# A change to a kernel

A Trainium2 kernel in raw Bass. Each change is traced through the code before it is run; then its result is given, and at the end why.

## The inputs

The reference program's inputs, by name, type and shape:

~~~text
x: float32 [8, 64, 512]
ctx_1024: float32 [8, 1601, 256]
L0_xattn_Wq: float32 [512, 2048]
L0_xattn_Wk: float32 [256, 2048]
L0_xattn_Wv: float32 [256, 2048]
L0_xattn_Wo: float32 [2048, 512]
L0_xattn_gq: float32 [128]
L0_xattn_gk: float32 [128]
L0_attn_w_attn: float32 [512, 1536]
L0_attn_b_attn: float32 [1536]
L0_attn_w_proj: float32 [512, 512]
L0_attn_b_proj: float32 [512]
L0_ffn_w_gate_up: float32 [4096, 512]
L0_ffn_w_proj: float32 [512, 2048]
~~~

## The kernel

This version passes the check below. Parts that the changes do not touch are left out, as marked.

~~~python
from contextlib import ExitStack
import concourse.bass as bass
import numpy as np
from concourse import mybir
F32 = mybir.dt.float32
F32R = mybir.dt.float32r
BF16 = mybir.dt.bfloat16
ALU = mybir.AluOpType
ACT = mybir.ActivationFunctionType
AX_X = mybir.AxisListType.X
P = 128
BANK = 512
KIB = 1024
class Region:
    def __init__(self, nc, start, end):
        self.nc, self.at, self.end = nc, start, end
    def take(self, name, shape, dt=F32):
        size = int(np.prod(shape[1:])) * mybir.dt.size(dt)
        size = -(-size // 32) * 32
        assert self.at + size <= self.end, (name, self.at, size, self.end)
        t = self.nc.alloc_sbuf_tensor_at(name, shape, dt, offset=self.at)
        self.at += size
        return t
class Engine:
    def __init__(self, done):
        self.done, self.count, self.items, self.waited = done, 0, [], {}
    def wait(self, *marks):
        for mark in marks:
            if mark is None:
                continue
            sem, value, key = mark
            if self.waited.get(key, 0) < value:
                self.waited[key] = value
                self.items.append(lambda e, s=sem, v=value: e.wait_ge(s, v))
    def do(self, emit):
        self.count += 1
        self.items.append(lambda e: emit(e).then_inc(self.done, 1))
        return (self.done, self.count, id(self.done))
    def quiet(self, emit):
        self.items.append(emit)
    def dma(self, chan, out, in_, **kw):
        chan.count += 16
        self.items.append(lambda e: e.dma_start(out, in_, **kw).then_inc(chan.sem, 16))
        return (chan.sem, chan.count, id(chan.sem))
    def last(self):
        return (self.done, self.count, id(self.done)) if self.count else None
class Channel:
    def __init__(self, sem):
        self.sem, self.count = sem, 0
    def last(self):
        return (self.sem, self.count, id(self.sem)) if self.count else None
def perceiver_block(nc, x, ctx, ctxT, wq, wk, wkT, wv, wo, gq, gk, w_attn, b_qk, b_v, w_proj, b_proj,
                    wguT, wpT, out):
    B, TQ, DM = x.shape
    TK, CD = ctx.shape[1], ctx.shape[2]
    HD = gq.shape[0]
    H = wq.shape[1] // HD
    NT = B * TQ
    MT = NT // P
    KD = DM // P
    KC = CD // P
    HQ = H * TQ
    GH = BANK // HD
    NG = H // GH
    TT = -(-TK // P)
    SH = 16
    SD = DM // SH
# ... lines 68 to 73 stand in the diff
    assert HD == P and HQ == 2 * BANK and TQ * B == BANK and DM == BANK
    with ExitStack() as whole:
        def sem(name):
            return whole.enter_context(nc.semaphore(name))
        PE, DVE, ACTE, POOL, SP = (Engine(sem(f"s_{n}")) for n in ("pe", "dve", "act", "pool", "sp"))
        engines = (PE, DVE, ACTE, POOL)
        channels = []
        def chans(name, n):
            c = [Channel(sem(f"c_{name}{i}")) for i in range(n)]
            channels.extend(c)
            return c
        def everything():
            return [m for m in [e.last() for e in engines] + [c.last() for c in channels] if m]
        def take_over(*who):
            marks = everything()
            for e in who:
                e.wait(*marks)
        ps = whole.enter_context(nc.psum_tensor("ps", [P, 8 * BANK], F32))
        def bank(i, n=1):
            return ps[:, i * BANK:(i + n) * BANK]
        bank_free = [[] for _ in range(8)]
        qk_dram = nc.dram_tensor("qk_scratch", [B, P, KC * HQ], F32, kind="Internal").ap()
        pc_dram = nc.dram_tensor("pc_scratch", [B, P, KC * HQ], F32, kind="Internal").ap()
        tern_dram = nc.dram_tensor("ternary_scratch", [P, 3 * NJ, 4, BANK], BF16, kind="Internal").ap()
        base = -(-nc.sbuf_base // 32) * 32
        lasting_end, keys_end, top = base + 10 * KIB, base + 66 * KIB, nc.sbuf_top // 32 * 32
        lasting = Region(nc, base, lasting_end)
        ident = lasting.take("ident", [P, P])
        neg_half = lasting.take("neg_half", [P, 16])
        resid = lasting.take("resid", [P, MT, DM])
# ... lines 104 to 108 left out
        stat = lasting.take("stat", [P, MT, 8])
# ... lines 110 to 114 left out
        m_half = POOL.do(lambda e: e.memset(neg_half[:], -0.5))
        POOL.wait(m_id0)
        m_ident = POOL.do(lambda e: e.affine_select(
            out=ident[:], in_=ident[:], compare_op=ALU.not_equal, fill=1.0, base=0,
            pattern=[[-1, P]], channel_multiplier=1))
# ... lines 120 to 127 left out
        def passes3(dst, l_hi, l_lo, r_hi, r_lo, first, last):
            PE.quiet(lambda e: e.matmul(dst, l_hi, r_hi, start=first, stop=False))
            PE.quiet(lambda e: e.matmul(dst, l_hi, r_lo, start=False, stop=False))
            return PE.do(lambda e: e.matmul(dst, l_lo, r_hi, start=False, stop=last))
        def split_hi(src, hi, ready):
            ACTE.wait(*ready)
            return ACTE.do(lambda e: e.copy(hi, src))
        def split_lo(src, hi, lo, m_hi, ready):
            DVE.wait(m_hi, *ready)
            return DVE.do(lambda e: e.tensor_tensor(lo, src, hi.bitcast(F32), ALU.subtract))
        def split(src, hi, lo, ready):
            m_hi = split_hi(src, hi, ready)
            return [m_hi, split_lo(src, hi, lo, m_hi, ready)]
        def copy_on(eng, dst, src):
            if eng is ACTE:
                return eng.do(lambda e: e.copy(dst, src))
            return eng.do(lambda e: e.tensor_copy(dst, src))
        def rsqrt_mean(dst, sums, scale, eps, ready):
            n = dst.shape[-1]
            DVE.wait(*ready)
            m = DVE.do(lambda e: e.tensor_scalar(dst, sums, scale, eps, ALU.mult, ALU.add))
            POOL.wait(m, m_half)
            return POOL.do(lambda e: e.tensor_tensor(dst, dst, neg_half[:, 0:n], ALU.pow))
        def row_stats(m, ready):
            DVE.wait(*ready)
            a = DVE.do(lambda e: e.bn_stats(stat[:, m, 0:6], resid[:, m, :]))
            DVE.wait(a)
# ... lines 155 to 172 stand in the diff
                PE.wait(a, m_ident, *bank_free[bk])
                for k in range(KD):
                    t = PE.do(lambda e, k=k: e.transpose(
# ... lines 176 to 193 stand in the diff
        cT_raw = keys.take("cT_raw", [P, 3, KC, P])
        cT_hi = keys.take("cT_hi", [P, 2, KC, P], F32R)
        cT_lo = keys.take("cT_lo", [P, 2, KC, P], F32R)
        sq = keys.take("sq", [P, NG, BANK])
        k_rstd = keys.take("k_rstd", [P, 2, H])
        fq_raw = keys.take("fq_raw", [P, KC, HQ])
        work = Region(nc, keys_end, top)
        xT_hi = work.take("xT_hi", [P, KD, NT], F32R)
        xT_lo = work.take("xT_lo", [P, KD, NT], F32R)
        q_n = work.take("q_n", [P, 2, BANK])
        wq_raw = work.take("wq_raw", [P, 2, KD, BANK])
        wq_hi = work.take("wq_hi", [P, 2, KD, BANK], F32R)
        wq_lo = work.take("wq_lo", [P, 2, KD, BANK], F32R)
# ... lines 207 to 221 left out
        def load_group(g):
            SP.wait(*[m for ms in wq_split.get(g - 2, []) for m in ms])
# ... lines 224 to 233 left out
        def wk_piece(i):
            return i // NG, slice(i % NG * BANK, (i % NG + 1) * BANK)
        def load_wk(i):
            k, cols = wk_piece(i)
            SP.wait(*(wk_split[i - 2] if i >= 2 else []))
            wk_in[i] = SP.dma(c_wk[i % 2], wk_raw[:, i % 2], wk_v[:, k, cols])
        def split_wk(i):
            k, cols = wk_piece(i)
            wk_split.append(split(wk_raw[:, i % 2], wk_hi[:, k, cols], wk_lo[:, k, cols], [wk_in[i]]))
        load_group(0)
        load_wkT(0)
        SP.wait(c_x[MT].last())
        gains_in = SP.dma(c_x[MT], gk_col[:], gk.rearrange("(d a) -> d a", a=1))
# ... lines 247 to 253 stand in the diff
        for k in range(KD):
            split_wq(0, k)
        NQT = NG * MT
        Q_BANKS, T_BANKS, F_BANKS = (7, 0, 1), (2, 3), (4, 5, 6)
        q_summed, q_r, q_normed, q_turned = {}, {}, {}, {}
        qT_ready = {g: [] for g in range(NG)}
# ... lines 260 to 262 left out
        def q_matmul(n):
            g, m = divmod(n, MT)
            bk = Q_BANKS[n % 3]
            cols = slice(m * P, (m + 1) * P)
            PE.wait(*xT_ready[m], *bank_free[bk])
# ... lines 268 to 289 left out
        def q_turn(n):
            tb = T_BANKS[n % 2]
            PE.wait(q_normed[n], *bank_free[tb])
# ... lines 293 to 296 left out
        def q_store(n):
            g, m = divmod(n, MT)
            tb = T_BANKS[n % 2]
            src = bank(tb).rearrange("p (h t) -> p h t", h=GH)
# ... lines 301 to 309 left out
        def fold(g, c):
# ... lines 311 to 313 left out
            for h in range(GH):
                fb = F_BANKS[nf % 3]
                nf += 1
                PE.wait(*bank_free[fb])
                done = passes3(bank(fb), wkT_hi[:, h, c * P:(c + 1) * P], wkT_lo[:, h, c * P:(c + 1) * P],
                               qT_hi[:, g % 2, h], qT_lo[:, g % 2, h], True, True)
                eng = DVE if h == 0 else ACTE
                eng.wait(done, folded_out[c], first_kept[c])
# ... lines 322 to 324 left out
            cols = slice(g * GH * TQ, (g + 1) * GH * TQ)
# ... lines 326 to 367 left out
        LAG_AV = TT + 3
        tiles = [(b, t, min(P, TK - t * P)) for b in range(B) for t in range(TT)]
        work = Region(nc, keys_end, top)
# ... lines 371 to 390 left out
        pc_out = work.take("pc_out", [P, KC, HQ])
        c_fq, c_cT, c_cn = chans("fq", 1), chans("cT", 3), chans("cn", 3)
        c_pc = chans("pc", 1)
        c_w, c_tern = chans("w", 1), chans("tern", 1)
        S_BANK, AV_BANK = 2, 4
# ... lines 396 to 398 left out
        cT_split, cn_split = {}, {}
# ... lines 400 to 406 left out
        evacuated, pc_stored, diag_ready, scaled_out = {}, {}, {}, {}
        SUB_ON_POOL = ()
# ... lines 409 to 412 left out
        def load_cn(s):
            b, t, n = tiles[s]
            SP.wait(*cn_split.get(s - 3, []))
            cn_in[s] = SP.dma(c_cn[s % 3], cn_raw[0:n, s % 3, :], ctx[b, t * P:t * P + n, :])
# ... lines 417 to 420 left out
        def split_cn(s):
            b, t, n = tiles[s]
            cn_split[s] = split(cn_raw[0:n, s % 3], cn_hi[0:n, s % 2], cn_lo[0:n, s % 2],
                                [cn_in[s], cn_used.get(s - 2)])
        def load_fq(b):
            SP.wait(*[m for ms in fq_split.get(b - 1, []) for m in ms])
            fq_in[b] = SP.dma(c_fq[0], fq_raw[:], qk_dram[b].rearrange("p (k n) -> p k n", k=KC))
        def split_fq(b):
            ready = [fq_in[b], fq_used[b - 1]] if b else first_kept
            fq_split[b] = [split(fq_raw[:, k], fq_hi[:, k], fq_lo[:, k], ready) for k in range(KC)]
        N = len(tiles)
        def ring_slot(s):
            return ring[0:tiles[s][2], s % RING]
        def key_bank(s, g):
            b, t, n = tiles[s]
            kb, cols, i = g % 2, slice(g * BANK, (g + 1) * BANK), s % 2
# ... lines 437 to 455 left out
        def key_rstd(s, sums):
# ... lines 457 to 460 left out
            POOL.wait(a, m_half)
            r_ready[s] = POOL.do(lambda e: e.tensor_tensor(rs, rs, neg_half[0:n, 0:H], ALU.pow))
        def scores(s):
            b, t, n = tiles[s]
            i = s % 2
            PE.wait(*[m for ms in fq_split[b] for m in ms], s_scaled.get(s - 1))
# ... lines 467 to 497 left out
        def subtract_max(u):
            b, t, n = tiles[u]
            eng = POOL if t in SUB_ON_POOL else DVE
            eng.wait(max_ready[b], s_scaled[u], maxed[u])
# ... lines 502 to 510 left out
        def numerator_lo(u):
            n = tiles[u][2]
            DVE.wait(exped[u], *p_ready[u], p_used.get(u - 2))
            p_ready[u].append(DVE.do(lambda e: e.tensor_tensor(
                p_lo[0:n, u % 2], ring_slot(u), p_hi[0:n, u % 2].bitcast(F32), ALU.subtract)))
            slot_free[u] = slot_free.get(u, []) + p_ready[u]
# ... lines 517 to 543 left out
        def spread_reciprocals(b):
# ... lines 545 to 550 left out
            for half in range(2):
# ... lines 552 to 554 left out
                copied.append(a)
            return copied[2:]
        def normalise_context(b):
            DVE.wait(*spread_reciprocals(b), *evacuated[b])
            a = DVE.do(lambda e: e.tensor_tensor(
                pc_out[:], pc_out[:], recip[:].unsqueeze(1).broadcast_to([P, KC, HQ]), ALU.mult))
            scaled_out[b] = a
            SP.wait(a)
            pc_stored[b] = SP.dma(c_pc[0], pc_dram[b].rearrange("p (k n) -> p k n", k=KC), pc_out[:])
# ... lines 564 to 579 stand in the diff
            if t == 0:
                PE.wait(*evacuated.get(b - 1, []))
            for half in range(2):
                cc = slice(c2 * P, (c2 + 1) * P)
                hh = slice(half * BANK, (half + 1) * BANK)
                dst = bank(AV_BANK + c2 * 2 + half)
                done = passes3(dst, cn_hi[0:n, v % 2, cc], cn_lo[0:n, v % 2, cc],
# ... lines 587 to 589 left out
        def evacuate(v):
            b = tiles[v][0]
            evacuated[b] = []
            for c2, eng in ((0, ACTE), (1, DVE)):
                eng.wait(p_used[v], pc_stored.get(b - 1))
                src = bank(AV_BANK + 2 * c2, 2)
# ... lines 596 to 600 left out
        pieces = []
# ... lines 602 to 609 left out
        def ternary_load(i):
            SP.wait(tern.get("abs"), tern.get("sgn"))
            tern["in"] = SP.dma(c_w[0], w_raw[:], pieces[i][0])
# ... lines 613 to 643 left out
        NH3 = 3
        value_work = Region(nc, keys_end, top)
        wv_hi = value_work.take("wv_hi", [P, NH3, KC, HD], F32R)
        wv_lo = value_work.take("wv_lo", [P, NH3, KC, HD], F32R)
        wo_hi = value_work.take("wo_hi", [P, NH3, DM], F32R)
        wo_lo = value_work.take("wo_lo", [P, NH3, DM], F32R)
# ... lines 650 to 652 left out
        v_used, wo_used, pc_split, wv_split, wo_split = {}, {}, {}, {}, {}
        wv_in, wo_in, pc_in = {}, {}, {}
        def load_v_weights(g):
            heads = range((g - 2) * GH, (g - 1) * GH) if g >= 2 else ()
            SP.wait(*[m for h in heads for m in wv_split[h] + wo_split[h]])
            wv_in[g] = SP.dma(c_wv[g % 2], wv_raw[:, g % 2], wv_v[:, :, g * BANK:(g + 1) * BANK])
            wo_in[g] = SP.dma(c_wo[g % 2], wo_raw[:, g % 2], wo_v[:, g * GH:(g + 1) * GH, :])
        def split_head_weights(head):
            g, h, i = head // GH, head % GH, head % NH3
            wv_split[head] = split(wv_raw[:, g % 2, :, h * HD:(h + 1) * HD], wv_hi[:, i], wv_lo[:, i],
                                   [wv_in[g], v_used.get(head - NH3)])
            wo_split[head] = split(wo_raw[:, g % 2, h], wo_hi[:, i], wo_lo[:, i],
                                   [wo_in[g], wo_used.get(head - NH3)])
        def group_cols(g, c2):
            return slice(c2 * HQ + g * GH * TQ, c2 * HQ + (g + 1) * GH * TQ)
        def load_pc(g, b0, b1, channels2, queue):
            heads = range((g - 2) * GH, (g - 1) * GH) if g >= 2 else ()
            queue.wait(*[m for h in heads for m in pc_split[h]], pc_stored[b1 - 1])
            for c2 in range(KC):
                pc_in.setdefault(g, []).append(queue.dma(
                    channels2[c2], pc_raw[g % 2][:, b0:b1, c2, :],
                    pc_dram[b0:b1, :, group_cols(g, c2)].rearrange("b p n -> p b n")))
        load_cT(0)
# ... lines 676 to 681 stand in the diff
            key, num, av = s < N, 0 <= u < N, 0 <= v < N
            if key and s + 3 < N:
# ... lines 684 to 694 stand in the diff
                track_max(s - 1)
            sums = []
            sq_done = []
# ... lines 698 to 704 stand in the diff
                if key:
                    sums.append(key_sum(s, g, sq_done[g]))
                if g == 1 and 1 <= s - 1 < N and tiles[s - 1][1] != TT - 1:
# ... lines 708 to 713 stand in the diff
                tile_maxima(tiles[s - 1][0])
            if num:
                numerator_hi(u)
                track_sum(u)
            if piece is not None:
                ternary_groups(piece)
            if s == 0:
                for c in range(KC):
                    fold(NG - 1, c)
                stage1_marks = everything()
            if s == 1:
                for eng in (DVE, ACTE, POOL, SP):
                    eng.wait(*stage1_marks)
                PE.wait(*[m for ms in bank_free[2:] for m in ms])
# ... lines 728 to 730 left out
                ternary_load(0)
                scores(0)
                scale_scores(0)
                split_cT(2)
# ... lines 735 to 741 stand in the diff
                keys_over = [s_done[N - 1], r_ready[N - 1], s_scaled[N - 1], maxed[N - 1], *sq_free2[NG - 1],
                             *[m for ms in fq_split[B - 1] for m in ms], cT_in[N - 1], tern["out"], tern["stored"]]
                SP.wait(*keys_over)
                load_v_weights(0)
                load_v_weights(1)
            if s == N + 1:
                for eng in (DVE, ACTE):
                    eng.wait(*keys_over)
                for head in range(NH3):
                    split_head_weights(head)
            if ahead and tiles[u][1] == TT - 1:
# ... lines 753 to 755 left out
            if av:
# ... lines 757 to 763 left out
                if v == N - 1:
                    denominators(b)
                weighted_context(v, 1)
                if last_tile and b < B - 1:
                    denominators(b)
                    evacuate(v)
            if key and s + 1 < N and tiles[s + 1][1] == 0:
                split_fq(tiles[s + 1][0])
                if tiles[s + 1][0] + 1 < B:
                    load_fq(tiles[s + 1][0] + 1)
            if piece is not None:
                ternary_round(piece)
# ... lines 776 to 786 stand in the diff
        oT_lo = value_work.take("oT_lo", [P, 2, NT], F32R)
        attn_end = keys_end + 102 * KIB
        assert value_work.at <= attn_end
        attn_weights = Region(nc, attn_end, top)
        wa_hi = attn_weights.take("wa_hi", [P, 2, KD, BANK], F32R)
# ... lines 792 to 797 stand in the diff
            pc_split[head] = []
            for k in range(KC):
                pc_split[head] += split(pc_raw[g % 2][:, :, k, qs], pc_hi[:, i, k], pc_lo[:, i, k],
                                        [*pc_in[g], v_used.get(head - NH3)])
        av_out = pc_scaled
        V_BANKS, O_BANK = (0, 1), 4
        v_bank_free = [k_free[0], k_free[1]]
        v_done, o_split, o_scaled = {}, {}, {}
        def value_head(head):
            i, bk = head % NH3, V_BANKS[head % 2]
            PE.wait(*wv_split[head], *pc_split[head], *v_bank_free[head % 2])
            for k in range(KC):
                done = passes3(bank(bk), wv_hi[:, i, k], wv_lo[:, i, k],
                               pc_hi[:, i, k].rearrange("p b q -> p (b q)"), pc_lo[:, i, k].rearrange("p b q -> p (b q)"),
                               k == 0, k == KC - 1)
            v_used[head] = v_done[head] = done
        def store_head(head):
# ... lines 815 to 829 stand in the diff
        w_src = [wa_v[:, :, 0:BANK], wa_v[:, :, BANK:2 * BANK], wa_v[:, :, 2 * BANK:3 * BANK], wpr_v]
        c_wa = chans("wa", 2)
        wa_in, wa_split, wa_used = {}, {}, {}
        def load_wa(n, dst, ready):
            SP.wait(*ready)
            wa_in[n] = (SP.dma(c_wa[n % 2], dst, w_src[n]), dst)
        def split_wa(n, k):
# ... lines 837 to 849 stand in the diff
                if head + 2 >= NH3:
                    split_head_weights(head + 2)
                split_head(head + 2)
            g, h = divmod(head + 2, GH)
            if h == GH - 1 and head + 2 < H and g + 2 < NG:
                load_v_weights(g + 2)
                load_pc(g + 2, 0, B, c_g[2 * (g % 2):2 * (g % 2) + 2], SP)
            if head == 3 * GH - 1:
                load_wa(0, pc_raw0[:].rearrange("p b k n -> p (b k n)").rearrange("p (k n) -> p k n", k=8)[:, 0:KD],
                        [m for h2 in range(2 * GH, 3 * GH) for m in pc_split[h2]])
                load_wa(1, pc_raw0[:].rearrange("p b k n -> p (b k n)").rearrange("p (k n) -> p k n", k=8)[:, KD:2 * KD], [])
            if head >= 3 * GH + 1 and head < H:
                for n in range(2):
# ... lines 863 to 923 stand in the diff
        for idx, (m0, j) in enumerate([(m0, j) for m0 in range(0, MT, 2) for j in qk_order]):
            n, jj = j // PW, j % PW
            toks = slice(m0 * P, (m0 + 2) * P)
            bk = (0, 1, 4, 5)[idx % 4]
            PE.wait(*y_ready[m0], *y_ready[m0 + 1], *[m for ms in wa_split[n] for m in ms], *bank_free[bk])
            for k in range(KD):
                ws = slice(jj * P, (jj + 1) * P)
                done = passes3(bank(bk)[:, 0:2 * P], wa_hi[:, n, k, ws], wa_lo[:, n, k, ws],
                               yT_hi[:, k, toks], yT_lo[:, k, toks], k == 0, k == KD - 1)
            wa_used[n] = done
            DVE.wait(done, b_in[0])
            a = DVE.do(lambda e, j=j, bk=bk, toks=toks: e.tensor_scalar(
# ... lines 936 to 942 left out
        def values(m):
            bk = 6 + m % 2
            PE.wait(*y_ready[m], *[x for ms in wa_split[2] for x in ms], *bank_free[bk])
            cols = slice(m * P, (m + 1) * P)
# ... lines 947 to 949 left out
            DVE.wait(done, b_in[1])
# ... lines 951 to 953 left out
        def causal_scores(m):
            for r in range(4):
                PE.wait(qk_ready[m], *bank_free[r])
            for j in range(HPB):
                for r in range(4):
                    rows = slice(r * SD, (r + 1) * SD)
                    for half in range(2):
                        tk = slice(m * P + half * TQ, m * P + (half + 1) * TQ)
                        dst = ps[half * TQ:(half + 1) * TQ, r * BANK + j * TQ:r * BANK + (j + 1) * TQ]
                        done = PE.do(lambda e, dst=dst, rows=rows, j=j, tk=tk: e.matmul(
                            dst, qkT[rows, j, tk], qkT[rows, NQK // 2 + j, tk], start=True, stop=True))
            i = m % 2
            DVE.wait(done, m_mask, *sc_used.get(m - 2, []))
            parts = []
            for r in range(4):
                parts.append(DVE.do(lambda e, r=r: e.scalar_tensor_tensor(
                    out=sc[:, i].rearrange("p (j r) k -> p r j k", r=4)[:, r],
                    in0=bank(r)[:, 0:HPB * TQ].rearrange("p (j k) -> p j k", j=HPB),
                    scalar=float(SD) ** -0.5,
                    in1=mask[:].unsqueeze(1).broadcast_to([P, HPB, TQ]), op0=ALU.mult, op1=ALU.add)))
                bank_free[r] = [parts[-1]]
            DVE.wait(*parts)
            a = DVE.do(lambda e: e.tensor_reduce(mx[:, i], sc[:, i], AX_X, ALU.max))
            DVE.wait(a)
# ... lines 978 to 983 stand in the diff
        def causal_probs(m):
            i = m % 2
            DVE.wait(a_done[m])
            a = DVE.do(lambda e: e.tensor_reduce(rs4[:, i], sc[:, i], AX_X, ALU.add))
            DVE.wait(a)
            a = DVE.do(lambda e: e.reciprocal(rs4[:, i], rs4[:, i]))
            pd_done[m] = []
            for half, eng in ((0, DVE), (1, POOL)):
                hp = slice(half * TQ, (half + 1) * TQ)
                eng.wait(a, *diag_used[m - 2], POOL.last() if eng is POOL else None)
                pd_done[m].append(eng.do(lambda e, hp=hp: e.tensor_tensor(
                    p_diag[hp, i, :, hp], sc[hp, i], rs4[hp, i].unsqueeze(2).broadcast_to([TQ, SH, TQ]), ALU.mult)))
            sc_used[m] = pd_done[m]
        def attend(m):
            copied = {}
            diag_used[m] = []
            for step in range(5):
                if step < 4:
                    g, tb = step, 4 + step % 2
                    PE.wait(*pd_done[m], m_ident, *bank_free[tb])
# ... lines 1004 to 1010 left out
                if step >= 1:
                    g = step - 1
                    PE.wait(copied[g], v_ready[m], *(bank_free[6] if g == 0 else []))
# ... lines 1014 to 1021 left out
        def store_attended(m):
            cols, done = slice(m * P, (m + 1) * P), attended[m]
            aT_ready[m] = split(bank(6).rearrange("p (k t) -> p k t", k=KD), aT_hi[:, :, cols], aT_lo[:, :, cols],
                                [done])
            bank_free[6] = aT_ready[m]
        def add_bias(m):
            POOL.wait(*stats_done, b_in[2])
            return POOL.do(lambda e: e.tensor_tensor(resid[:, m, :], resid[:, m, :], bias_o[:], ALU.add))
        def output(m):
            cols = slice(m * P, (m + 1) * P)
            bk = 7
            PE.wait(*aT_ready[m], *[x for ms in wa_split[3] for x in ms], *bank_free[bk])
            for k in range(KD):
                done = passes3(bank(bk), aT_hi[:, k, cols], aT_lo[:, k, cols], wa_hi[:, 1, k], wa_lo[:, 1, k],
                               k == 0, k == KD - 1)
            DVE.wait(done, biased[m])
# ... lines 1038 to 1044 stand in the diff
        stats = []
        values(0)
        values(1)
        causal_scores(0)
        causal_exp(0)
        values(2)
        causal_probs(0)
        values(3)
        causal_scores(1)
# ... lines 1054 to 1077 stand in the diff
        hT_lo = work.take("hT_lo", [P, 2, BANK], F32R)
# ... lines 1079 to 1102 stand in the diff
        g_banks, u_banks = (0, 6), (1, 7)
        def down(f, marks):
            PE.wait(*marks, *wide[3 * (f // 4) + 2])
            for m in range(MT):
                cols = slice(m * P, (m + 1) * P)
                dst, w = bank(2 + m), wt[:, 3 * (f // 4) + 2, f % 4]
                PE.wait(*(bank_free[2 + m] if f == 0 else []))
                PE.quiet(lambda e, dst=dst, w=w, cols=cols: e.matmul(
                    dst, hT_hi[:, f % 2, cols], w, start=f == 0, stop=False))
                d = PE.do(lambda e, dst=dst, w=w, cols=cols: e.matmul(
                    dst, hT_lo[:, f % 2, cols], w, start=False, stop=f == FT - 1))
                if f == FT - 1:
                    down_done[m] = d
# ... lines 1116 to 1138 stand in the diff
            bank_free[ub] = [a]
            mk = split(hT[:, f % 2], hT_hi[:, f % 2], hT_lo[:, f % 2], [a])
            ACTE.wait(*sq5_free[f % 2])
            q = ACTE.do(lambda e, f=f: e.activation(h_sq[:, f % 2], hT[:, f % 2], ACT.Square))
            POOL.wait(q, sq_m)
            if f == 0:
                sq_m = POOL.do(lambda e: e.tensor_scalar(sq_sum[:], h_sq[:, 0], 1.0, 0.0, ALU.mult, ALU.add))
            else:
                sq_m = POOL.do(lambda e, f=f: e.tensor_tensor(sq_sum[:], sq_sum[:], h_sq[:, f % 2], ALU.add))
            sq5_free[f % 2] = [sq_m]
            if fc == 0:
                wide[3 * j + 2] = widen(3 * j + 2, (DVE, POOL, ACTE, POOL))
# ... lines 1151 to 1157 left out
        PE.wait(sq_m, m_ones_col, *bank_free[7])
# ... lines 1159 to 1171 left out
        SP.wait(*everything())
# ... lines 1173 to 1212 left out
~~~

## The check

Each version is built for the chip and then run in the instruction-level simulator with its race detector on. The run must end, and the outputs must be finite and agree with the reference within bounds. A version can fail by a data race, a semaphore race, a deadlock, NaN or inf, wrong values, a read of memory that it has not written, or a refusal by the build. The simulator fills memory that was never written with NaN and refuses most reads of bytes that still belong to an earlier tile.

## Change 1, to the kernel above

~~~diff
--- before.py
+++ after.py
@@ -68,6 +68,7 @@
     FF = wpT.shape[0]
     FT = FF // P
     NJ = FF // BANK
+    NQK = 2 * DM // P
     GROUP = 64
     LN_EPS = 1e-5
     FFN_EPS = float(np.finfo(np.float32).eps)
@@ -155,18 +156,15 @@
             a = DVE.do(lambda e: e.bn_aggr(stat[:, m, 6:8], stat[:, m, 0:6]))
             DVE.wait(a)
             return DVE.do(lambda e: e.tensor_scalar(stat[:, m, 7:8], stat[:, m, 7:8], LN_EPS, None, ALU.add))
-        def normalise_T(stats, hiT, loT, banks, normed):
-            inverse_root = []
-            for m in range(MT):
-                POOL.wait(m_half, stats[m])
-                inverse_root.append(POOL.do(lambda e, m=m: e.tensor_tensor(
-                    stat[:, m, 7:8], stat[:, m, 7:8], neg_half[:, 0:1], ALU.pow)))
+        def layer_norm(hiT, loT, banks, normed):
             nb = normed.shape[1]
             readers = [[] for _ in range(nb)]
-            done, turned = [], {}
-            def norm(m):
+            turned, ready = {}, {}
+            def turn(m, stats):
+                POOL.wait(m_half, stats, POOL.last())
+                r = POOL.do(lambda e: e.tensor_tensor(stat[:, m, 7:8], stat[:, m, 7:8], neg_half[:, 0:1], ALU.pow))
                 nrm = normed[:, m % nb, :]
-                DVE.wait(inverse_root[m], *readers[m % nb])
+                DVE.wait(r, *readers[m % nb])
                 a = DVE.do(lambda e: e.tensor_scalar(
                     nrm, resid[:, m, :], stat[:, m, 6:7], stat[:, m, 7:8], ALU.subtract, ALU.mult))
                 bk = banks[m % len(banks)]
@@ -176,18 +174,12 @@
                         bank(bk)[:, k * P:(k + 1) * P], nrm[:, k * P:(k + 1) * P], ident[:]))
                 readers[m % nb] = [t]
                 turned[m] = t
-                return bk
-            def store(m, bk):
+            def store(m):
+                bk = banks[m % len(banks)]
                 src = bank(bk).rearrange("p (k t) -> p k t", k=KD)
-                marks = split(src, hiT[:, :, m * P:(m + 1) * P], loT[:, :, m * P:(m + 1) * P], [turned[m]])
-                bank_free[bk] = marks
-                done.append(marks)
-            bk = norm(0)
-            for m in range(MT):
-                nxt = norm(m + 1) if m + 1 < MT else None
-                store(m, bk)
-                bk = nxt
-            return done
+                ready[m] = split(src, hiT[:, :, m * P:(m + 1) * P], loT[:, :, m * P:(m + 1) * P], [turned[m]])
+                bank_free[bk] = ready[m]
+            return turn, store, ready
         keys = Region(nc, lasting_end, keys_end)
         wk_hi = keys.take("wk_hi", [P, KC, H * HD], F32R)
         wk_lo = keys.take("wk_lo", [P, KC, H * HD], F32R)
@@ -247,7 +239,12 @@
         load_group(1)
         load_wkT(1)
         stats = [row_stats(m, [x_in[m]]) for m in range(MT)]
-        xT_ready = normalise_T(stats, xT_hi, xT_lo, [0, 1], q_n)
+        x_turn, x_store, xT_ready = layer_norm(xT_hi, xT_lo, [0, 1], q_n)
+        for m in range(MT + 1):
+            if m < MT:
+                x_turn(m, stats[m])
+            if m >= 1:
+                x_store(m - 1)
         DVE.wait(gains_in)
         m_gain = DVE.do(lambda e: e.scalar_tensor_tensor(
             out=gain[:], in0=gain[:], scalar=float(HD) ** -0.5, in1=gk_col[:], op0=ALU.mult, op1=ALU.mult))
@@ -564,16 +561,15 @@
         def normalise_last():
             b, width = B - 1, GH * TQ
             DVE.wait(*spread_reciprocals(b), p_used[N - 1], pc_stored[b - 1], *keys_over)
-            marks = []
-            for g in range(NG):
+            def scale(g):
                 cols = slice(g * width, (g + 1) * width)
                 dst = pc_raw[g][:, b] if g < 2 else pc_out[:, :, cols]
-                marks.append(DVE.do(lambda e, dst=dst, cols=cols: e.tensor_tensor(
+                pc_scaled.append(DVE.do(lambda e: e.tensor_tensor(
                     dst, bank(AV_BANK, 4).rearrange("p (c n) -> p c n", c=KC)[:, :, cols],
                     recip[:, cols].unsqueeze(1).broadcast_to([P, KC, width]), ALU.mult)))
                 if g < 2:
-                    pc_in[g].append(marks[-1])
-            return marks
+                    pc_in[g].append(pc_scaled[-1])
+            return scale
         def weighted_context(v, c2):
             b, t, n = tiles[v]
             PE.wait(*p_ready[v], *cn_split[v])
@@ -676,6 +672,7 @@
         load_cT(1)
         load_cT(2)
         split_cT(0)
+        piece_slots = [s for s in range(2, N) if s < LAG_AV or tiles[s][1] in (1, 4, 6, 8, 10)][:len(pieces)]
         next_piece = 0
         for s in range(N + LAG_AV):
             u, v = s - LAG_P, s - LAG_AV
@@ -684,11 +681,12 @@
                 load_cT(s + 3)
             if 0 <= u + 2 < N:
                 load_cn(u + 2)
-            piece = next_piece if s % 2 == 0 and s >= 2 and next_piece < len(pieces) else None
-            if s >= 2 and s % 2 == 1 and next_piece < len(pieces):
-                ternary_load(next_piece)
+            piece = next_piece if s in piece_slots else None
             if 1 <= s - 1 < N:
                 scale_scores(s - 1)
+            if av and v not in cn_split:
+                numerator_lo(v)
+                split_cn(v)
             if num and u not in subbed:
                 subtract_max(u)
             if 0 <= s - 1 < N and tiles[s - 1][1] == TT - 1:
@@ -698,7 +696,7 @@
             for g in range(NG):
                 if key:
                     sq_done.append(key_square(s, g, key_bank(s, g)))
-                if g == 1 and num:
+                if g == NG - 1 and num:
                     exponential(u)
                 if g == 0 and s + 1 < N and s != 1:
                     split_cT(s + 1)
@@ -708,6 +706,8 @@
                     track_max(s - 1)
                 if g == 2 and piece is not None:
                     ternary_abs(piece)
+                    if piece + 1 < len(pieces):
+                        ternary_load(piece + 1)
             if key:
                 key_rstd(s, sums)
             if 0 <= s - 1 < N and tiles[s - 1][1] == TT - 1:
@@ -735,7 +735,7 @@
             ahead = not key and num and u + 1 < N
             if ahead and tiles[u][1] < TT - 1:
                 subtract_max(u + 1)
-            if num:
+            if num and not key:
                 numerator_lo(u)
                 split_cn(u)
             if s == N:
@@ -776,11 +776,8 @@
                 next_piece += 1
         assert next_piece == len(pieces)
         loop_over = everything()
-        pc_scaled = normalise_last()
-        SP.wait(*pc_scaled)
-        pc_stored[B - 1] = SP.dma(
-            c_pc[0], pc_dram[B - 1].rearrange("p (k n) -> p k n", k=KC)[:, :, 2 * GH * TQ:],
-            pc_out[:, :, 2 * GH * TQ:])
+        pc_scaled = []
+        scale_last = normalise_last()
         pc_hi = value_work.take("pc_hi", [P, NH3, KC, B, TQ], F32R)
         pc_lo = value_work.take("pc_lo", [P, NH3, KC, B, TQ], F32R)
         oT_hi = value_work.take("oT_hi", [P, 2, NT], F32R)
@@ -792,6 +789,45 @@
         wa_lo = attn_weights.take("wa_lo", [P, 2, KD, BANK], F32R)
         for eng in (DVE, ACTE, POOL):
             eng.wait(*loop_over)
+        work = Region(nc, keys_end, attn_end)
+        yT_hi = work.take("yT_hi", [P, KD, NT], F32R)
+        yT_lo = work.take("yT_lo", [P, KD, NT], F32R)
+        qkT_at = work.at
+        qkT = work.take("qkT", [P, NQK, NT])
+        v_nat = work.take("v_nat", [P, MT, DM])
+        aT_hi = work.take("aT_hi", [P, KD, NT], F32R)
+        aT_lo = work.take("aT_lo", [P, KD, NT], F32R)
+        assert value_work.at <= work.at
+        bias_v = work.take("bias_v", [P, DM])
+        bias_o = work.take("bias_o", [P, DM])
+        bias_qk = work.take("bias_qk", [P, NQK])
+        mask = work.take("mask", [P, TQ])
+        mask_b = work.take("mask_b", [P, TQ])
+        sc = work.take("sc", [P, 2, SH, TQ])
+        mx = work.take("mx", [P, 2, SH])
+        rs4 = work.take("rs4", [P, 2, SH])
+        p_diag = work.take("p_diag", [P, 2, SH, P])
+        pT = work.take("pT", [P, 4, BANK])
+        wa_raw3 = work.take("wa_raw3", [P, KD, BANK])
+        normed = attn_weights.take("normed", [P, 2, DM])
+        c_b4 = chans("b4", 3)
+        SP.wait(*loop_over)
+        b_in = [
+            SP.dma(c_b4[0], bias_qk[:], b_qk),
+            SP.dma(c_b4[1], bias_v[:], b_v.partition_broadcast(P)),
+            SP.dma(c_b4[2], bias_o[:], b_proj.partition_broadcast(P)),
+        ]
+        NEG = -1.0e30
+        z1 = POOL.do(lambda e: e.memset(mask[:], 0.0))
+        z2 = POOL.do(lambda e: e.memset(mask_b[:], 0.0))
+        z3 = POOL.do(lambda e: e.memset(p_diag[:], 0.0))
+        POOL.wait(z1, z2)
+        z1 = POOL.do(lambda e: e.affine_select(out=mask[:], in_=mask[:], compare_op=ALU.is_ge, fill=NEG, base=0,
+                                               pattern=[[-1, TQ]], channel_multiplier=1))
+        z2 = POOL.do(lambda e: e.affine_select(out=mask_b[:], in_=mask_b[:], compare_op=ALU.is_ge, fill=NEG,
+                                               base=-TQ, pattern=[[-1, TQ]], channel_multiplier=1))
+        DVE.wait(z1, z2)
+        m_mask = DVE.do(lambda e: e.tensor_copy(mask[TQ:P], mask_b[TQ:P]))
         def split_head(head):
             g, h, i = head // GH, head % GH, head % NH3
             qs = slice(h * TQ, (h + 1) * TQ)
@@ -815,15 +851,17 @@
             i, bk = head % 2, V_BANKS[head % 2]
             o_split[head] = split(bank(bk), oT_hi[:, i], oT_lo[:, i], [v_done[head], wo_used.get(head - 2)])
             v_bank_free[i] = o_split[head]
-        def project_head(head):
-            i, j = head % 2, head % NH3
-            PE.wait(*o_split[head], *wo_split[head], *(av_out if head == 0 else []))
+        def project_heads(heads):
             done = []
             for m in range(MT):
                 cols = slice(m * P, (m + 1) * P)
-                done.append(passes3(bank(O_BANK + m), oT_hi[:, i, cols], oT_lo[:, i, cols], wo_hi[:, j], wo_lo[:, j],
-                                    head == 0, head == H - 1))
-            wo_used[head] = done[-1]
+                for head in heads:
+                    i, j = head % 2, head % NH3
+                    PE.wait(*o_split[head], *wo_split[head], *(av_out if head == 0 else []))
+                    wo_used[head] = passes3(
+                        bank(O_BANK + m), oT_hi[:, i, cols], oT_lo[:, i, cols], wo_hi[:, j], wo_lo[:, j],
+                        head == 0, head == H - 1)
+                done.append(wo_used[head])
             return done
         wa_v = w_attn.rearrange("(k p) n -> p k n", p=P)
         wpr_v = w_proj.rearrange("(k p) n -> p k n", p=P)
@@ -837,13 +875,22 @@
             mark, raw = wa_in[n]
             wa_split.setdefault(n, []).append(split(
                 raw[:, k], wa_hi[:, n % 2, k], wa_lo[:, n % 2, k], [mark, wa_used.get(n - 2)]))
+        scale_last(0)
         split_head(0)
+        for g in range(1, NG):
+            scale_last(g)
+        SP.wait(*pc_scaled)
+        pc_stored[B - 1] = SP.dma(
+            c_pc[0], pc_dram[B - 1].rearrange("p (k n) -> p k n", k=KC)[:, :, 2 * GH * TQ:],
+            pc_out[:, :, 2 * GH * TQ:])
         split_head(1)
         for head in range(H + 1):
             if head < H:
                 value_head(head)
-            if head >= 1:
-                o_done = project_head(head - 1)
+            if 1 <= head < H - 1:
+                project_heads([head - 1])
+            if head == H:
+                o_done = project_heads([H - 2, H - 1])
             if head < H:
                 store_head(head)
             if head + 2 < H:
@@ -863,61 +910,31 @@
                     split_wa(n, head - 3 * GH - 1)
         for n in range(2):
             split_wa(n, 3)
-        NQK = 2 * DM // P
-        stats = []
-        for m in range(MT):
-            DVE.wait(o_done[m])
-            a = DVE.do(lambda e, m=m: e.tensor_tensor(resid[:, m, :], resid[:, m, :], bank(O_BANK + m), ALU.add))
-            bank_free[O_BANK + m] = [a]
-            stats.append(row_stats(m, [a]))
-        bank_free[0] = v_bank_free[0]
-        bank_free[1] = v_bank_free[1]
-        bank_free[2] = bank_free[3] = []
+        for i in range(2):
+            bank_free[i] = v_bank_free[i]
+            bank_free[2 + i] = []
+        take_over(SP)
         over = Region(nc, lasting_end, keys_end)
         w_bf = over.take("w_bf", [P, 3 * NJ, 4, BANK], BF16)
-        work = Region(nc, keys_end, attn_end)
-        yT_hi = work.take("yT_hi", [P, KD, NT], F32R)
-        yT_lo = work.take("yT_lo", [P, KD, NT], F32R)
-        qkT = work.take("qkT", [P, NQK, NT])
-        v_nat = work.take("v_nat", [P, MT, DM])
-        aT_hi = work.take("aT_hi", [P, KD, NT], F32R)
-        aT_lo = work.take("aT_lo", [P, KD, NT], F32R)
-        bias_v = work.take("bias_v", [P, DM])
-        bias_o = work.take("bias_o", [P, DM])
-        bias_qk = work.take("bias_qk", [P, NQK])
-        mask = work.take("mask", [P, TQ])
-        mask_b = work.take("mask_b", [P, TQ])
-        sc = work.take("sc", [P, 2, SH, TQ])
-        mx = work.take("mx", [P, 2, SH])
-        rs4 = work.take("rs4", [P, 2, SH])
-        p_diag = work.take("p_diag", [P, 2, SH, P])
-        pT = work.take("pT", [P, 4, BANK])
-        normed = attn_weights.take("normed", [P, 2, DM])
         wa_raw2 = over.take("wa_raw2", [P, KD, BANK])
-        wa_raw3 = work.take("wa_raw3", [P, KD, BANK])
-        c_b4, c_wbf = chans("b4", 3), chans("wbf", 1)
-        take_over(SP, ACTE, POOL)
-        DVE.wait(*[c.last() for c in channels])
-        b_in = [
-            SP.dma(c_b4[0], bias_qk[:], b_qk),
-            SP.dma(c_b4[1], bias_v[:], b_v.partition_broadcast(P)),
-            SP.dma(c_b4[2], bias_o[:], b_proj.partition_broadcast(P)),
-        ]
+        c_wbf = chans("wbf", 1)
         load_wa(2, wa_raw2[:], [])
         load_wa(3, wa_raw3[:], [])
         w_bf_in = SP.dma(c_wbf[0], w_bf[:], tern_dram)
-        y_ready = normalise_T(stats, yT_hi, yT_lo, [2, 3], normed)
-        NEG = -1.0e30
-        z1 = POOL.do(lambda e: e.memset(mask[:], 0.0))
-        z2 = POOL.do(lambda e: e.memset(mask_b[:], 0.0))
-        z3 = POOL.do(lambda e: e.memset(p_diag[:], 0.0))
-        POOL.wait(z1, z2)
-        z1 = POOL.do(lambda e: e.affine_select(out=mask[:], in_=mask[:], compare_op=ALU.is_ge, fill=NEG, base=0,
-                                               pattern=[[-1, TQ]], channel_multiplier=1))
-        z2 = POOL.do(lambda e: e.affine_select(out=mask_b[:], in_=mask_b[:], compare_op=ALU.is_ge, fill=NEG,
-                                               base=-TQ, pattern=[[-1, TQ]], channel_multiplier=1))
-        DVE.wait(z1, z2)
-        m_mask = DVE.do(lambda e: e.tensor_copy(mask[TQ:P], mask_b[TQ:P]))
+        def add_value_output(m):
+            DVE.wait(o_done[m])
+            a = DVE.do(lambda e: e.tensor_tensor(resid[:, m, :], resid[:, m, :], bank(O_BANK + m), ALU.add))
+            bank_free[O_BANK + m] = [a]
+            return row_stats(m, [a])
+        y_turn, y_store, y_ready = layer_norm(yT_hi, yT_lo, [2, 3], normed)
+        stats = {}
+        for m in range(MT + 2):
+            if m < MT:
+                stats[m] = add_value_output(m)
+            if 1 <= m <= MT:
+                y_turn(m - 1, stats[m - 1])
+            if m >= 2:
+                y_store(m - 2)
         qk_ready = {}
         PW = BANK // P
         qk_order = [c for pair in zip(range(NQK // 2), range(NQK // 2, NQK)) for c in pair]
@@ -978,6 +995,7 @@
             a = DVE.do(lambda e: e.tensor_tensor(
                 sc[:, i], sc[:, i], mx[:, i].unsqueeze(2).broadcast_to([P, SH, TQ]), ALU.subtract))
             shifted[m] = a
+            return done
         def causal_exp(m):
             ACTE.wait(shifted[m])
             a_done[m] = ACTE.do(lambda e: e.activation(sc[:, m % 2], sc[:, m % 2], ACT.Exp))
@@ -1038,7 +1056,7 @@
             a = DVE.do(lambda e: e.tensor_tensor(resid[:, m, :], resid[:, m, :], bank(bk), ALU.add))
             bank_free[bk] = [a]
             return row_stats(m, [a])
-        stats_done = [x for ms in y_ready for x in ms]
+        stats_done = [x for m in range(MT) for x in y_ready[m]]
         biased = [add_bias(m) for m in range(MT)]
         for k in range(KD):
             split_wa(2, k)
@@ -1054,24 +1072,45 @@
         causal_exp(1)
         for k in range(KD):
             split_wa(3, k)
+        work = Region(nc, keys_end, top)
+        zT_hi = work.take("zT_hi", [P, KD, NT], F32R)
+        zT_lo = work.take("zT_lo", [P, KD, NT], F32R)
+        assert work.at == qkT_at
+        wt = work.take("wt", [P, 3 * NJ, 4, BANK], F32R)
+        z_turn, z_store, z_ready = layer_norm(zT_hi, zT_lo, [2, 3], normed)
+        wide = {}
+        def widen(blk, on):
+            marks = []
+            for k in range(4):
+                eng = on[k]
+                eng.wait(w_bf_in, *([qk_read] if blk < 2 else []), POOL.last() if eng is POOL else None)
+                if eng is POOL:
+                    marks.append(POOL.do(lambda e, k=k: e.tensor_scalar(
+                        wt[:, blk, k], w_bf[:, blk, k], 1.0, 0.0, ALU.mult, ALU.add)))
+                else:
+                    marks.append(copy_on(eng, wt[:, blk, k], w_bf[:, blk, k]))
+            return marks
+        stats = []
         for m in range(MT):
             if m + 1 < MT:
                 causal_probs(m + 1)
             if m + 2 < MT:
-                causal_scores(m + 2)
+                qk_read = causal_scores(m + 2)
             attend(m)
             if m + 2 < MT:
                 causal_exp(m + 2)
             store_attended(m)
             if m >= 1:
                 stats.append(output(m - 1))
+            if m >= 2:
+                z_turn(m - 2, stats[m - 2])
+                wide[m - 2] = widen(m - 2, (POOL, ACTE, POOL, POOL))
+            if m >= 3:
+                z_store(m - 3)
         stats.append(output(MT - 1))
-        work = Region(nc, keys_end, top)
-        wt = work.take("wt", [P, 3 * NJ, 4, BANK], F32R)
-        zT_at = work.at
-        zT_hi = work.take("zT_hi", [P, KD, NT], F32R)
-        zT_lo = work.take("zT_lo", [P, KD, NT], F32R)
-        normed = work.take("normed5", [P, 2, DM])
+        attention_over = everything()
+        z_turn(MT - 2, stats[MT - 2])
+        z_store(MT - 3)
         silu = work.take("silu", [P, 2, BANK])
         hT = work.take("hT", [P, 2, BANK])
         hT_hi = work.take("hT_hi", [P, 2, BANK], F32R)
@@ -1079,24 +1118,8 @@
         h_sq = work.take("h_sq", [P, 2, BANK])
         sq_sum = work.take("sq_sum", [P, BANK])
         h_rstd = lasting.take("h_rstd", [P, MT])
-        y_out = nc.alloc_sbuf_tensor_at("y_out", [P, MT, DM], F32, offset=zT_at)
+        y_out = nc.alloc_sbuf_tensor_at("y_out", [P, MT, DM], F32, offset=keys_end)
         c_out = chans("out", MT)
-        take_over(DVE, ACTE, POOL)
-        def widen(blk, on):
-            marks = []
-            for k in range(4):
-                eng = on[k]
-                eng.wait(w_bf_in)
-                if eng is POOL:
-                    marks.append(POOL.do(lambda e, k=k: e.tensor_scalar(
-                        wt[:, blk, k], w_bf[:, blk, k], 1.0, 0.0, ALU.mult, ALU.add)))
-                else:
-                    marks.append(copy_on(eng, wt[:, blk, k], w_bf[:, blk, k]))
-            return marks
-        z_ready = normalise_T(stats, zT_hi, zT_lo, [0, 1], normed)
-        wide = {}
-        for blk in (0, 1):
-            wide[blk] = widen(blk, (POOL, ACTE, POOL, DVE))
         h_free = [[], []]
         sq_m = None
         sq5_free = [[], []]
@@ -1116,23 +1139,31 @@
             return d
         down_done = {}
         pending = None
+        def gate_or_up(f, up, m0, m1):
+            bk, blk = (u_banks if up else g_banks)[f % 2], 3 * (f // 4) + up
+            ws, toks = slice(f % 4 * P, (f % 4 + 1) * P), slice(m0 * P, m1 * P)
+            PE.wait(*wide[blk], *bank_free[bk], *[x for m in range(m0, m1) for x in z_ready[m]])
+            for k in range(KD):
+                PE.quiet(lambda e, k=k: e.matmul(
+                    bank(bk)[:, toks], wt[:, blk, k, ws], zT_hi[:, k, toks], start=k == 0, stop=False))
+                done = PE.do(lambda e, k=k: e.matmul(
+                    bank(bk)[:, toks], wt[:, blk, k, ws], zT_lo[:, k, toks], start=False, stop=k == KD - 1))
+            return done
+        gate_or_up(0, 0, 0, 2)
+        gate_or_up(0, 1, 0, 2)
+        z_turn(MT - 1, stats[MT - 1])
+        z_store(MT - 2)
+        z_store(MT - 1)
+        for eng in (DVE, ACTE, POOL):
+            eng.wait(*attention_over)
         for f in range(FT):
             j, fc = f // 4, f % 4
-            ws = slice(fc * P, (fc + 1) * P)
-            for bk, blk in ((g_banks[f % 2], 3 * j), (u_banks[f % 2], 3 * j + 1)):
-                PE.wait(*wide[blk], *bank_free[bk])
-                for m0, m1 in (((0, 2), (2, MT)) if f == 0 and blk == 0 else ((0, MT),)):
-                    PE.wait(*[x for m in range(m0, m1) for x in z_ready[m]])
-                    toks = slice(m0 * P, m1 * P)
-                    for k in range(KD):
-                        PE.quiet(lambda e, bk=bk, blk=blk, k=k, ws=ws, toks=toks: e.matmul(
-                            bank(bk)[:, toks], wt[:, blk, k, ws], zT_hi[:, k, toks], start=k == 0, stop=False))
-                        done = PE.do(lambda e, bk=bk, blk=blk, k=k, ws=ws, toks=toks: e.matmul(
-                            bank(bk)[:, toks], wt[:, blk, k, ws], zT_lo[:, k, toks], start=False, stop=k == KD - 1))
-                if blk == 3 * j:
-                    ACTE.wait(done, *h_free[f % 2])
-                    m_silu = ACTE.do(lambda e, f=f, bk=bk: e.activation(silu[:, f % 2], bank(bk), ACT.Silu))
-                    bank_free[bk] = [m_silu]
+            gb = g_banks[f % 2]
+            done = gate_or_up(f, 0, 2 if f == 0 else 0, MT)
+            ACTE.wait(done, *h_free[f % 2])
+            m_silu = ACTE.do(lambda e, f=f, gb=gb: e.activation(silu[:, f % 2], bank(gb), ACT.Silu))
+            bank_free[gb] = [m_silu]
+            done = gate_or_up(f, 1, 2 if f == 0 else 0, MT)
             ub = u_banks[f % 2]
             DVE.wait(m_silu, done, *h_free[f % 2])
             a = DVE.do(lambda e, f=f, ub=ub: e.tensor_tensor(hT[:, f % 2], silu[:, f % 2], bank(ub), ALU.mult))
~~~

### Trace

1. Hunks in order.
- `NQK` moves up.
- `normalise_T` becomes `layer_norm`, with `turn` and `store` per row tile.
- The x stage uses it with banks 0 and 1.
- `normalise_last` returns `scale(g)`.
- The main loop changes. Ternary pieces follow `piece_slots`, and `ternary_load(piece + 1)` comes after `ternary_abs(piece)`. `numerator_lo` and `split_cn` run for `v` near the top while keys remain. `exponential` moves to `g == NG - 1`.
- Attention tensors, bias DMAs and masks are made before the head loop.
- `project_heads` replaces `project_head`, and the last two heads are joined.
- The takeover shrinks to SP.
- `causal_scores` returns `done`.
- zT and `wt` are placed over yT and qkT, with z work inside the attention loop.
- `y_out` moves to `keys_end`, and `gate_or_up` runs early for tokens 0 to 255.

2. Sizes. HD = P = 128 and HQ = 1024. `TQ:P` halves give TQ = 64, so B = 8, H = 16, GH = 4, NG = 4, NT = 512, MT = 4 and KD = 4. Scores fill banks 2 and 3, and the context fills banks 4 to 7, so KC = 2.

3. `layer_norm`, x stage. The emission is turn 0, turn 1, store 0, turn 2, store 1, turn 3, store 2, store 3. Turn 2 reuses bank 0, and `PE.wait(a, m_ident, *bank_free[bk])` sees store 0's marks. Slot m % 2 of `q_n` is guarded by `readers`. The pow waits on `stats`, and DVE waits on `r`. This part holds.

4. `scale_last`. `pc_scaled` is filled for g = 0 before `split_head(0)`, whose `*pc_in[0]` then contains that mark. The other three groups follow before the head loop. `av_out` is the same list object, so `project_heads([0])` waits on all four scalings before its `start` matmuls touch banks 4 to 7. The DMA of `pc_out` is issued before any `load_pc(2, ...)`, which waits on `pc_stored[7]`.

5. `project_heads`. Heads 0 to 13 go singly. At head == 16 the call is `[14, 15]`. `store_head(15)` needs `wo_used[13]`, set at iteration 14. Slots 14 % 3 = 2 and 15 % 3 = 0 differ. `start` is true only for head 0 and `stop` only for head 15, per bank. This is correct.

6. Is the moved `split_cn` still ahead of the load that reuses its raw slot? The load is
`SP.wait(*cn_split.get(s - 3, []))`
`cn_in[s] = SP.dma(c_cn[s % 3], cn_raw[0:n, s % 3, :], ...)`
and the loop calls `load_cn(u + 2)`. That call therefore looks up `cn_split.get(u - 1, [])`. In the old loop `split_cn(u - 1)` ran at the end of the previous trip, so the entry existed.

7. In the new loop, while `key` holds, `if num and not key` is false. The split comes only from `if av and v not in cn_split: ... split_cn(v)`, which stands below `load_cn(u + 2)` in the same trip. LAG_P is in a left-out line, but its range can be bounded. `numerator_lo(v)` reads `exped[v]`, and `exponential(u)` is emitted later in the trip, so v < u is required and v <= u - 1.

8. First reuse: take the trip with u = 1. `load_cn(3)` looks up `cn_split.get(0, [])`. `split_cn(0)` is emitted in this trip at the earliest, below the load, so the lookup gives `[]` and no wait is added. The DMA for tile 3 writes slot 3 % 3 = 0, where tile 0 lies. Afterwards `split_cn(0)` reads `cn_raw[0:n, 0]` on ACTE and DVE, waiting only for `cn_in[0]`. For u = 2, `load_cn(4)` looks up tile 1, also absent. The same pattern repeats for every u up to the end of the keys.

9. Could another SP wait supply the order? Earlier in the trip SP may wait for a cT split, and in an earlier trip for a ternary mark. Those marks belong to instructions already emitted on ACTE or DVE, while the reads of slot 0 are later instructions there. An earlier count cannot cover them. `cn_in[0]` itself is first waited on inside `split_cn(0)`. The DMA page says two DMAs are ordered only by a wait on the first one's completion semaphore. The write of tile 3 is thus unordered with the read of tile 0.

10. Both DMAs also raise `c_cn[0]`. The conflicting bytes are written before the completion increments, so the memory conflict comes first.

11. Ring slots. `slot_free[u]` gains the `numerator_lo` read one or more trips later, below `scale_scores(s - 1)`. Whether this opens another reuse depends on RING and lines 467 to 497, which are left out. `ternary_load(piece + 1)` is safe only if `tern["sgn"]` is set in `ternary_abs`, and those lines are left out as well.

12. Early memory. POOL memsets and bias DMAs land at 56 KiB and above past `keys_end`, after `loop_over` but not after the scalings that read `recip` and write `pc_out`. Both addresses are in left-out lines, so this stays open.

13. z stage. zT covers yT, and its stores follow a PE transpose later than every yT reader. `wt` blocks 0 and 1 cover qkT exactly (16 KiB), and `qk_read` is the last scores matmul of m = 3. Turns use banks 2 and 3 after the last `causal_scores`, guarded by `bank_free`. Later blocks wait on `attention_over`.

14. `gate_or_up` starts tokens 256 to 511 with `start=True` after the group for tokens 0 to 255 has ended. The PSUM page says this clears bits and keeps data, so the first half survives.

15. Weighing. The `cn_raw` reuse lacks its wait for any admissible LAG_P and comes in stage 2, ahead of every later stage. The increments of the shared semaphore follow the write. The open places of steps 11 and 12 rank below. The forecast is a data race on `cn_raw` at `load_cn(3)`.

Verdict before the run: it fails with a data race (chance of passing: 5 in 100).

### Result

The version failed with a data race.

~~~text
RaceCondition: Single-core race (core 0)
WRITE(cn_raw_89) without proper synchronization with prior op READ(cn_raw_89) which is DVE instruction #324, but this WRITE is only synchronized with DVE instructions through #321. The current op is SDMA packets on HWDGE queue of SP (qSPDynamicHW) engines 0,1,2,3,4,5,6,7,8,9,10,11,12,13,14,15 (#76 on engine 0).
Prior Instruction I-8923 : DVE TensorTensor wait:S[c_cn0]>=16 out=[dt.float32r@cn_lo_91_set:[[512, 128], [1, 256]]] in=[dt.float32@cn_raw_89_set:[[768, 128], [1, 256]], dt.float32@cn_hi_90_set:[[512, 128], [1, 256]]] op=AluOpType.subtract  update:S[s_dve]++1
Current Instruction I-16529 :  SP DMACopy out=[dt.float32@cn_raw_89_set:[[768, 128], [1, 256]]] in=[dt.float32@in_ctx_set+98304:[[256, 128], [1, 256]]] queue=qSPDynamicHW mode=Copy oob_is_err=True cce_op=AluOpType.bypass single_packet=False ant_dge_precooked=True  update:S[c_cn0]+=16
~~~

## Trying a fix

Steps 6 to 8 found this: ctx offset 98304 is 384 rows of 256, tile 3, loaded into slot 0; DVE #324 is `split_lo` of tile 0, but SP waited only through #321. The split must precede `load_cn`, and `v + 3` names exactly the tile that reuses slot `v % 3`.

~~~diff
--- before.py
+++ after.py
@@ -680,12 +680,12 @@
             if key and s + 3 < N:
                 load_cT(s + 3)
-            if 0 <= u + 2 < N:
-                load_cn(u + 2)
+            if av and v not in cn_split:
+                numerator_lo(v)
+                split_cn(v)
+            if 0 <= v + 3 < N:
+                load_cn(v + 3)
             piece = next_piece if s in piece_slots else None
             if 1 <= s - 1 < N:
                 scale_scores(s - 1)
-            if av and v not in cn_split:
-                numerator_lo(v)
-                split_cn(v)
             if num and u not in subbed:
                 subtract_max(u)
~~~

`load_cn(v + 3)` now finds both marks of `cn_split[v]`, which also follow `cn_in[v]`, so bytes and semaphore are ordered. Every added wait names an instruction emitted earlier, so no cycle arises. `numerator_lo(v)` also moves ahead of `scale_scores(s - 1)`, which can only help ring reuse. No memory is added. The remaining risk is a later fault that the first hid, such as the early masks over `pc_out` or `recip`, whose addresses are left out. Chance of passing: 77 in 100.

The patched version passed the check.

The pass bears out the cause, and the patch cures the fault; the patched version was not run on a chip. The late split stays. SP transfers issued after `load_cn(v + 3)` now queue behind that split's marks. `LAG_P` is left out, so the print does not show whether `v + 3` names the same tile as `u + 2`; if v < u - 1, the patch also puts each load in a later trip. Moving `numerator_lo(v)` above `scale_scores(s - 1)` was not tested alone. Placing the load directly below the unmoved block would give it the same marks. The ring and mask remarks in the forecast guess at left-out lines.

## Why change 1 failed

The Trainium skill's page "DMA: Bandwidth & Descriptors" says that DMA engines do not wait on semaphores: the sequencer that issues a transfer does the waiting, before it dispatches. So a transfer that overwrites bytes which another engine has still to read must be ordered after that read by a wait, direct or through a chain, and here the kernel's own dictionary lookup has to supply it. In the passing kernel each trip with `num` ran `split_cn(u)`, so the marks were recorded before the next trip's load looked them up. A chip could load tile 3 over tile 0 before it is split; how often is not run.

The trace in hindsight. The forecast was right, and by the real cause. Steps 6 to 8 decided it.

Step 7 could not read LAG_P, whose line is left out; it took v <= u - 1 from the printed wait on `exped[v]` and the order of the trip, which suffices. On step 10's shared `c_cn[0]`: in the patched version tile 3's load waits for tile 0's split, which itself waited for tile 0's load.

Steps 11 and 12 rested on left-out lines. The patched version keeps the new place of `ternary_load(piece + 1)` and the early masks and biases, and the check found no race there. It does not keep `numerator_lo(v)` below `scale_scores(s - 1)`, so its pass does not settle the ring question of step 11 for the order as the change had it.

To carry over. When an instruction is moved later in a software-pipelined loop, check that each `.get(..., [])` lookup that has to order a reuse is still evaluated after the marks are recorded, because a missing entry silently becomes no wait. A missing entry is harmless where nothing has used the slot yet or where another wait gives the order.
